# A change to a kernel

A Trainium2 kernel in raw Bass. Each change is traced through the code before it is run; then its result is given, and at the end why.

## The inputs

The reference program's inputs, by name, type and shape:

~~~text
L0_attn_x: float32 [4, 512, 128]
L0_attn_W_in: float32 [128, 128]
L0_attn_b_in: float32 [128]
L0_attn_log_A: float32 [128]
L0_attn_B_vec: float32 [128]
L0_attn_C: float32 [128, 128]
L0_attn_D: float32 [128]
L0_ffn_w_gate: float32 [352, 128]
L0_ffn_w_up: float32 [352, 128]
L0_ffn_w_down: float32 [128, 352]
L1_attn_Wq: float32 [128, 1024]
L1_attn_Wk: float32 [128, 1024]
L1_attn_Wv: float32 [128, 1024]
L1_attn_pre_proj: float32 [16, 16]
L1_attn_post_proj: float32 [16, 16]
L1_attn_mem_k: float32 [16, 16, 64]
L1_attn_mem_v: float32 [16, 16, 64]
L1_attn_Wo: float32 [1024, 128]
L1_attn_bo: float32 [128]
L1_ffn_w12: float32 [8, 256, 128]
L1_ffn_w3: float32 [8, 128, 128]
L1_ffn_shared_w1: float32 [512, 128]
L1_ffn_shared_w2: float32 [512, 128]
L1_ffn_shared_w3: float32 [128, 512]
L1_ffn_router_w: float32 [8, 128]
L1_ffn_expert_bias: float32 [8]
~~~

## The kernel

This version passes the check below. Parts that the changes do not touch are left out, as marked.

~~~python
import concourse.bass as bass
from concourse import mybir
from contextlib import ExitStack
F32 = mybir.dt.float32
I32 = mybir.dt.int32
BF16 = mybir.dt.bfloat16
ALU = mybir.AluOpType
ACT = mybir.ActivationFunctionType
AX = mybir.AxisListType
P = 128
B, T, D = 4, 512, 128
TT = T // P
FI, QB = 352, 16
FCH = [(0, 128), (128, 128), (256, 96)]
H, DH, MEM, TOPK = 16, 64, 16, 64
C = H * DH // P
NE, RH, SH = 8, 128, 4
UNITS = NE + SH
W = MEM + T
NT = [MEM + P * (t + 1) for t in range(TT)]
OFF = [sum(NT[:t]) for t in range(TT)]
STOT = sum(NT)
HEADS = B * H
TURNS = [(t, jt) for jt in range(TT) for t in range(jt, TT)]
DOWN = 2.0 ** -64
HIDDEN = -2.0 ** -4
LOW = -3e38
REST = 0x7FFFFFFF
WIN = 8
AIM = TOPK - 0.5
GAIN = 0.7
BELOW = -16.0
SAMPLE = (48, 128)
EPS = 1e-5
def mix_jobs():
    return iter(range(10))
def unit(i):
    return divmod(i, UNITS)
def mixed_layers_kernel(nc, xT, W_in, b_in, log_A, B_vec, Cm, Dv, w_gate, w_up, w_down, WqT, WkT, WvT,
                        pre, post, memkT, memvT, Wo, bo, w12T, w3T, s1T, s2T, s3T, rwT, ebias, steer, outT):
    ctx = ExitStack()
    with ctx:
        def sb(name, shape, dt=F32):
            return ctx.enter_context(nc.sbuf_tensor(name, shape, dt))
        def pb(name, cols):
            return ctx.enter_context(nc.psum_tensor(name, [P, cols], F32))
        names = {}
        def sem(name):
            if name not in names:
                names[name] = ctx.enter_context(nc.semaphore(name))
            return names[name]
        ident = sb("ident", [P, P])
# ... lines 53 to 56 left out
        earlier = sb("earlier", [P, NE, NE])
# ... lines 58 to 68 left out
        wq_s = sb("wq_s", [P, C, D])
        wk_s = sb("wk_s", [P, C, D])
        wv_s = sb("wv_s", [P, C, D])
        wo_s = sb("wo_s", [P, C, D])
        pre_s = sb("pre_s", [P, C, H])
        post_s = sb("post_s", [P, C, H])
        mk_s = sb("mk_s", [P, C, MEM])
        mv_s = sb("mv_s", [P, C, MEM])
        mixed = sb("mixed", [P, C, 4, D])
        AT = sb("AT", [P, H, D])
        G = sb("G", [P, H, MEM])
        Bw = sb("Bw", [P, H, D])
        Um = sb("Um", [P, 2, D])
        w12_s = sb("w12_s", [P, NE, 2 * RH])
        w3_s = sb("w3_s", [P, NE, D])
# ... lines 84 to 99 left out
        Y = [sb(f"Y{i}", [P, W]) for i in range(2)]
        U_st = [turned[:, 3 + i, :].rearrange("p (t d) -> p t d", t=TT) for i in range(2)]
        PT = turned[:, 0:3, :].rearrange("p i n -> p (i n)")[:, 0:P * len(TURNS)]
# ... lines 103 to 106 left out
        h_tok = [x[:, :, :].rearrange("p t n -> p (t n)")[:, 0:TT * FI].rearrange("p (t f) -> p t f", t=TT) for x in Sx + Ex]
        work = sb("work", [P, TT, W])
        qe = work[:, :, :].rearrange("p t n -> p (t n)")[:, 0:TT * FI]
        mixed_flat = mixed[:, :, :, :].rearrange("p c k d -> p (c k d)")
        def tiles_of(flat):
            return [flat[:, OFF[t]:OFF[t] + NT[t]] for t in range(TT)]
        y = [tiles_of(mixed_flat[:, STOT * i:STOT * i + STOT]) for i in range(2)]
# ... lines 114 to 124 left out
        away = sb("away", [P, TT])
        away2 = sb("away2", [P, TT])
        flips = sb("flips", [P, TT], I32)
# ... lines 128 to 141 left out
        RT = B * TT
# ... lines 143 to 154 left out
        bE = pb("bE", 512)
        bFGI = pb("bFGI", 1536)
        bF, bG, bI = (bFGI[:, 512 * i:512 * i + 512] for i in range(3))
        bH = pb("bH", 512)
# ... lines 159 to 161 left out
        octo = quad + [bE[:, :], bF, bG, bH[:, :]]
        block = ctx.enter_context(nc.Block())
        mm = nc.tensor.matmul
        loads = {
# ... lines 166 to 168 left out
                      for i, w in enumerate((w_gate, w_up))]
                     + [(wg_raw[0:96, i, 2, :], w[256:352, :]) for i, w in enumerate((w_gate, w_up))]
                     + [(wd_raw[:, :], w_down)],
            "w_qk": [(wq_s[:, :, :], WqT), (wk_s[:, :, :], WkT), (mk_s[:, :, :], memkT)]
                    + [(pre_s[64 * i:64 * i + 64, :, :], pre[i:i + 1, :, :].rearrange("a c k -> a (c k)")
                        .broadcast_to((64, C * H)).rearrange("p (c k) -> p c k", c=C)) for i in range(2)],
            "w_vo": [(wv_s[:, :, :], WvT), (wo_s[:, :, :], Wo), (mv_s[:, :, :], memvT)]
                    + [(post_s[64 * i:64 * i + 64, :, :], post[i:i + 1, :, :].rearrange("a c k -> a (c k)")
                        .broadcast_to((64, C * H)).rearrange("p (c k) -> p c k", c=C)) for i in range(2)],
            "w_moe": [(w12_s[:, :, :], w12T), (w3_s[:, :, :], w3T), (s1_s[:, :], s1T), (s2_s[:, :], s2T),
                      (s3_s[:, :, :], s3T), (rw_s[:, :], rwT), (eb_s[:, :], ebias.broadcast_to((P, NE)))],
        }
        LOADED = {k: 16 * len(v) for k, v in loads.items()}
        @block.sync
        def _(sp):
            for b in range(B):
                sp.dma_start(xr[:, b, :], xT[b, :, :]).then_inc(sem(f"x_loaded{b}"), 16)
            for key in ("w_small", "w_qk", "w_fp4", "w_vo", "w_moe"):
                for dst, src in loads[key]:
                    sp.dma_start(dst, src).then_inc(sem(key), 16)
            for b in range(B):
                sp.wait_ge(sem("out_ready"), b + 1)
                sp.dma_start(outT[b, :, :], xc[:, b, :]).then_inc(sem("stored"), 16)
            sp.wait_ge(sem("stored"), 16 * B)
        @block.tensor
        def _(pe):
            jobs = mix_jobs()
            def mix(k=1):
                for _ in range(k):
                    j = next(jobs)
                    pe.wait_ge(sem("mix_ready"), C * j + 1)
                    if j:
                        pe.wait_ge(sem("mix_copied"), j)
                    for i in range(1 if j < 9 else 2):
                        for c in range(C):
                            pe.wait_ge(sem("mix_ready"), C * j + c + 1)
                            if j < 8:
                                last = mm(bH[:, :], (wk_s if j < 4 else wv_s)[:, c, :], mixed[:, c, :, :], start=c == 0, stop=c == C - 1)
                            elif j == 8:
                                last = mm(bH[:, 0:H * MEM], wq_s[:, c, :], mixed[:, c, 0:2, :], start=c == 0, stop=c == C - 1)
                            else:
                                last = mm(bH[:, i * P:i * P + P], mixed[:, c, i, :], wo_s[:, c, :], start=c == 0, stop=c == C - 1)
                            if j < 9:
                                last.then_inc(sem("mix_used"), 1)
                    pe.drain().then_inc(sem("mix_done"), 1)
            def means(q, sequences):
                for b in sequences:
                    if q == 0:
                        pe.wait_ge(sem(f"x_loaded{b}"), 16)
                    elif q < 3:
                        pe.wait_ge(sem("res_ready"), B * (q - 1) + b + 1)
                    else:
                        pe.wait_ge(sem("sum_taken"), b + 1)
                    mm(quad[b], mean_w[:, :], xr[:, b, :], start=True, stop=True).then_inc(sem("ln_mean"), 1)
            def deviations(q):
                for b in range(B):
                    pe.wait_ge(sem("ln_sq"), B * q + b + 1)
                    for t in range(TT):
                        last = mm(quad[b][:, t:t + 1], sq[:, b, t * P:t * P + P], mean_w[:, 0:1], start=True, stop=True)
                    last.then_inc(sem("ln_var"), 1)
                for b in range(B):
                    pe.wait_ge(sem("ln_diag"), B * q + b + 1)
                    mm(quad[b], ones_w[:, :], diag[:, b, :], start=True, stop=True).then_inc(sem("ln_wide"), 1)
            pe.wait_ge(sem("const_ready"), 1)
            means(0, range(B))
            deviations(0)
            pe.wait_ge(sem("w_small"), LOADED["w_small"])
            for b in range(B):
                pe.wait_ge(sem("ln_out"), b + 1)
                mm(quad[b], win_s[:, :], xn[:, b, :], start=True, stop=True).then_inc(sem("u_done"), 1)
            mix(3)
            for b in range(B):
                pe.wait_ge(sem("scan_done"), b + 1)
                if b == 3:
                    pe.wait_ge(sem("res_ready"), 1)
                mm(octo[4 + b % 3], c_s[:, :], xc[:, b, :], start=True, stop=True).then_inc(sem("y_ssm"), 1)
            pe.wait_ge(sem("wq4_ready"), 1)
            pe.wait_ge(sem("ident_ready"), 1)
# ... lines 247 to 257 left out
                for t in range(TT):
                    last = nc.tensor.transpose(quad[b][:, t * P:t * P + P], xn[:, b, t * P:t * P + P], ident[:, :])
                last.then_inc(sem("xt_done"), 1)
            mix(1)
            for b in range(B):
                pe.wait_ge(sem("xq_ready"), b + 1)
                if b == 3:
                    pe.wait_ge(sem("xqT_copied"), 1)
                for t in range(TT):
                    last = nc.tensor.transpose(octo[4 + b % 3][:, t * P:t * P + P], xc[:, b, t * P:t * P + P], ident[:, :])
                last.then_inc(sem("xqT_done"), 1)
                if b < 2:
                    mix(1)
            def gate_up(b):
                pe.wait_ge(sem("xqT_copied"), b + 1)
                for t in range(TT):
                    i = TT * b + t
                    if i >= 2:
                        pe.wait_ge(sem("h_tok_done"), i - 1)
                    mm(quad[i % 2][:, 0:FI], sq[:, b, t * P:t * P + P], guT[:, 0, :], start=True, stop=True)
                    mm(quad[2 + i % 2][:, 0:FI], sq[:, b, t * P:t * P + P], guT[:, 1, :], start=True, stop=True).then_inc(sem("gu_done"), 1)
            gate_up(0)
            mix(1)
            for b in range(B):
                if b < B - 1:
                    gate_up(b + 1)
                    mix(1)
                pe.wait_ge(sem("hq_ready"), b + 1)
                for k, (o, n) in enumerate(FCH):
                    if b and k == 0:
# ... lines 288 to 296 left out
                last.then_inc(sem("down_done"), 1)
            means(2, (B - 1,))
            deviations(2)
            pe.wait_ge(sem("mix_copied"), 10)
            def keys(g):
                b, h = divmod(g, H)
                if g >= 4:
                    pe.wait_ge(sem("u_copied"), g - 3)
                elif g:
                    pe.wait_ge(sem("y_copied"), g)
                mm(bE[:, :], AT[:, h, :], xn[:, b, :], start=True, stop=True).then_inc(sem("y_done"), 1)
            def projected(g):
                b, h = divmod(g, H)
                pe.wait_ge(sem("y_copied"), min(g + 4, HEADS))
                for jt in range(TT):
                    done = mm(bE[:, jt * P:jt * P + P], xn[:, b, jt * P:jt * P + P], Bw[:, h, :], start=True, stop=True)
                done.then_inc(sem("projected"), 1)
            def scores(g):
# ... lines 315 to 320 left out
                for t in range(TT):
# ... lines 322 to 326 left out
                    else:
                        mm(scores_in[3][:, 0:MEM], x_t, k[:, 0:MEM], start=True, stop=True).then_inc(sem("s_done"), 1)
                        last = mm(scores_in[3][:, MEM:W], x_t, k[:, MEM:W], start=True, stop=True)
                    if t in (1, 3):
                        last.then_inc(sem("s_done"), 1)
            def turn_weights(g):
                pe.wait_ge(sem("spread_ready"), g + 1)
                for k, (t, jt) in enumerate(TURNS):
                    a = MEM + jt * P
                    last = mm(bFGI[:, k * P:k * P + P], Ex[g % 2][:, t, a:a + P], spread[:, t, :], start=True, stop=True)
                last.then_inc(sem("turned_all"), 1)
# ... lines 338 to 350 left out
            def found(g):
                pe.wait_ge(sem("pick_ready"), g + 1)
                mm(hits_in, ones_w[:, 0:1], pick[:, :, :], start=True, stop=True).then_inc(sem("hits_ready"), 1)
            def memory_values(b):
                pe.wait_ge(sem("mem_ready"), H * (b + 1))
                for i in range(2):
                    for t in range(TT):
                        last = nc.tensor.transpose(bFGI[:, i * T + t * P:i * T + t * P + P], mem_w[:, t, 8 * i:8 * i + 8, :], ident[:, :])
                last.then_inc(sem("memT_done"), 1)
                pe.wait_ge(sem("memT_copied"), b + 1)
                for i in range(2):
                    last = mm(bH[:, :], Um[:, i, :], memT[:, i, :], start=False, stop=i == 1)
                last.then_inc(sem("att_done"), 1)
# ... lines 364 to 389 left out
            def up(i):
# ... lines 391 to 401 left out
                mm(quad[i % 2], w1, xn[:, b, :], start=True, stop=True)
                mm(quad[2 + i % 2], w2, xn[:, b, :], start=True, stop=True).then_inc(sem("mo_up"), 1)
                if u == SH - 2:
                    pe.wait_ge(sem("gates_ready"), b + 1)
# ... lines 406 to 420 left out
        @block.scalar
        def _(act):
            cp = ACT.Copy
            jobs = mix_jobs()
            def mix_copy(k=1):
                for _ in range(k):
                    j = next(jobs)
                    act.wait_ge(sem("mix_done"), j + 1)
                    four = bH[:, :].rearrange("p (h d) -> p h d", h=4)
                    if j < 4:
                        last = nc.scalar.activation(AT[:, 4 * j:4 * j + 4, :], four, cp, scale=float(DH) ** -0.5)
                    elif j < 8:
                        last = nc.scalar.activation(Bw[:, 4 * j - 16:4 * j - 12, :], four, cp)
                    elif j == 8:
                        last = nc.scalar.activation(G[:, :, :], bH[:, 0:H * MEM].rearrange("p (h m) -> p h m", h=H), cp, scale=float(DH) ** -0.5)
                    else:
                        last = nc.scalar.activation(Um[:, :, :], bH[:, 0:2 * P].rearrange("p (i d) -> p i d", i=2), cp)
                    last.then_inc(sem("mix_copied"), 1)
            def squares(q, sequences):
                for b in sequences:
                    act.wait_ge(sem("ln_xc"), B * q + b + 1)
                    nc.scalar.activation(sq[:, b, :], xc[:, b, :], ACT.Square).then_inc(sem("ln_sq"), 1)
            def diagonals(q):
                for b in range(B):
                    act.wait_ge(sem("ln_inv"), B * q + b + 1)
                    nc.scalar.activation(rstd[:, TT * b:TT * b + TT], rstd[:, TT * b:TT * b + TT], ACT.Sqrt)
                    act.drain()
                    for t in range(TT):
                        last = nc.scalar.activation(diag[:, b, t * P:t * P + P], ident[:, :], cp, scale=rstd[:, TT * b + t:TT * b + t + 1])
                    last.then_inc(sem("ln_diag"), 1)
            act.wait_ge(sem("ident_ready"), 1)
            squares(0, range(B))
            diagonals(0)
            act.wait_ge(sem("w_small"), LOADED["w_small"])
            nc.scalar.activation(negA[:, :], vecs[:, 1:2], ACT.Exp).then_inc(sem("expA"), 1)
            act.wait_ge(sem("bB_ready"), 1)
            for b in range(B):
                act.wait_ge(sem("u_done"), b + 1)
                nc.scalar.activation(sq[:, b, :], quad[b], ACT.Identity, scale=vecs[:, 2:3], bias=bB[:, :]).then_inc(sem("scan_in_ready"), 1)
            mix_copy(3)
            act.wait_ge(sem("w4_turned"), 1)
            for i in range(2):
                nc.scalar.activation(guT[:, i, :], quad[i][:, 0:FI], cp)
# ... lines 464 to 468 left out
            for b in range(B):
                act.wait_ge(sem("xt_done"), b + 1)
                nc.scalar.activation(xc[:, b, :], quad[b], cp).then_inc(sem("x_tok_ready"), 1)
            mix_copy(1)
            for b in range(B):
                act.wait_ge(sem("xqT_done"), b + 1)
                nc.scalar.activation(sq[:, b, :], octo[4 + b % 3], cp).then_inc(sem("xqT_copied"), 1)
                if b < 2:
                    mix_copy(1)
            def silus(b):
                for i in range(TT * b, TT * b + TT):
                    act.wait_ge(sem("gu_done"), i + 1)
                    nc.scalar.activation(hsilu[:, i % 2, :], quad[i % 2][:, 0:FI], ACT.Silu).then_inc(sem("hsilu_ready"), 1)
            silus(0)
            mix_copy(1)
            for b in range(B):
                if b < B - 1:
                    silus(b + 1)
                    mix_copy(1)
                for k, (o, n) in enumerate(FCH):
                    act.wait_ge(sem("hqT_done"), 3 * b + k + 1)
                    nc.scalar.activation(hqT[0:n, b % 2, k, :], octo[4 + k][0:n, :], cp).then_inc(sem("hqT_copied"), 1)
            squares(2, range(B))
            diagonals(2)
            def key_copy(g):
                act.wait_ge(sem("y_done"), g + 1)
                if g >= 2:
                    act.wait_ge(sem("s_done"), 3 * (g - 1))
                nc.scalar.activation(Y[g % 2][:, MEM:W], bE[:, :], cp).then_inc(sem("y_copied"), 1)
            def first_tally(g):
                act.wait_ge(sem("fetched"), TT * (g + 1))
                act.wait_ge(sem("thr0_ready"), g + 1)
                for t in range(2, TT):
                    last = nc.scalar.activation(unread[1][:, OFF[t]:OFF[t] + NT[t]], Sx[g % 2][:, t, 0:NT[t]], ACT.Sign, bias=cf[g % 2][:, 0, t:t + 1],
                                                accum_out=above[:, t:t + 1])
                last.then_inc(sem("tallied0_last"), 1)
            def tally(g):
                act.wait_ge(sem("nthr1_ready"), g + 1)
                for t in range(TT):
                    last = nc.scalar.activation(unread[0][:, OFF[t]:OFF[t] + NT[t]], Sx[g % 2][:, t, 0:NT[t]], ACT.Sign, bias=nthr[g % 2][0][:, t:t + 1],
                                                accum_out=signs[:, t:t + 1])
                last.then_inc(sem("tallied"), 1)
            def count(g):
                act.wait_ge(sem("nthr2_ready"), g + 1)
                for t in range(TT):
                    last = nc.scalar.activation(unread[2][:, OFF[t]:OFF[t] + NT[t]], Sx[g % 2][:, t, 0:NT[t]], ACT.Sign, bias=nthr[g % 2][1][:, t:t + 1],
                                                accum_out=over[g % 2][:, t:t + 1])
                last.then_inc(sem("counted"), 1)
            def weigh(g):
                if g >= 2:
                    act.wait_ge(sem("turned_all"), g - 1)
                    act.wait_ge(sem("mem_ready"), g - 1)
                act.wait_ge(sem("nmax_ready"), g + 1)
                for t in range(TT):
                    nc.scalar.activation(Ex[g % 2][:, t, 0:NT[t]], Sx[g % 2][:, t, 0:NT[t]], ACT.Exp,
                                         bias=nmax[g % 2][:, t:t + 1], scale=1 / DOWN).then_inc(sem("exp_done"), 1)
            def turned_copy(g):
                act.wait_ge(sem("turned_all"), g + 1)
                if g:
                    act.wait_ge(sem("pv_done"), g)
                nc.scalar.activation(PT, bFGI[:, 0:P * len(TURNS)], cp).then_inc(sem("pt_copied"), 1)
            def value_copy(g):
                act.wait_ge(sem("projected"), g + 1)
                if g >= 2:
                    act.wait_ge(sem("pv_done"), g - 1)
                nc.scalar.activation(U_st[g % 2], bE[:, :].rearrange("p (t d) -> p t d", t=TT), cp).then_inc(sem("u_copied"), 1)
            def memory_copies(b):
                act.wait_ge(sem("memT_done"), b + 1)
                nc.scalar.activation(memT, bFGI[:, 0:2 * T].rearrange("p (i n) -> p i n", i=2), cp).then_inc(sem("memT_copied"), 1)
# ... lines 538 to 570 left out
        def _(dve):
            V = nc.vector
# ... lines 573 to 600 left out
            def centre(q, sequences):
                for b in sequences:
                    dve.wait_ge(sem("ln_mean"), B * q + b + 1)
                    V.tensor_tensor(xc[:, b, :], xr[:, b, :], quad[b], ALU.subtract).then_inc(sem("ln_xc"), 1)
            def scale(q):
                for b in range(B):
                    r = rstd[:, TT * b:TT * b + TT]
                    dve.wait_ge(sem("ln_var"), B * q + b + 1)
                    V.tensor_scalar(r, quad[b][:, 0:TT], EPS, None, ALU.add)
                    dve.drain()
                    V.reciprocal(r, r).then_inc(sem("ln_inv"), 1)
                for b in range(B):
                    dve.wait_ge(sem("ln_wide"), B * q + b + 1)
                    V.tensor_tensor(xn[:, b, :], xc[:, b, :], quad[b], ALU.mult).then_inc(sem("ln_out"), 1)
            centre(0, range(B))
            scale(0)
            dve.wait_ge(sem("w_small"), LOADED["w_small"])
# ... lines 618 to 627 left out
            dve.wait_ge(sem("w_fp4"), LOADED["w_fp4"])
# ... lines 629 to 643 left out
            def down_add(b):
                dve.wait_ge(sem("down_done"), b + 1)
                V.tensor_tensor(xr[:, b, :], xr[:, b, :], bE[:, :], ALU.add).then_inc(sem("res_ready"), 1)
# ... lines 647 to 659 left out
            dve.wait_ge(sem("w_moe"), LOADED["w_moe"])
            dve.wait_ge(sem("masks_ready"), 1)
            def free_for_fetch(g):
                if g >= 2:
                    dve.wait_ge(sem("exp_done"), TT * (g - 1))
                    dve.wait_ge(sem("counted"), g - 1)
            def fetch(g, tiles):
                for t in tiles:
                    if t != 1:
                        dve.wait_ge(sem("s_done"), 3 * g + (1, 0, 2, 3)[t])
                    V.tensor_tensor_reduce(out=Sx[g % 2][:, t, 0:NT[t]], in0=scores_in[t], in1=causal[:, W - NT[t]:W], scale=DOWN, scalar=LOW,
                                           op0=ALU.add, op1=ALU.max, accum_out=rmax[g % 2][:, t:t + 1]).then_inc(sem("fetched"), 1)
            def measure_first(g):
                dve.wait_ge(sem("fetched"), TT * g + 1)
                V.tensor_reduce(size[g % 2][:, 0:1], Sx[g % 2][:, 0, MEM:MEM + SAMPLE[0]], AX.X, ALU.add, apply_absolute_value=True)
            def measure_others(g):
                dve.wait_ge(sem("fetched"), TT * g + 4)
                V.tensor_reduce(size[g % 2][:, 1:TT], Sx[g % 2][:, 1:TT, MEM:MEM + SAMPLE[1]], AX.X, ALU.add,
                                apply_absolute_value=True).then_inc(sem("sized"), 1)
            def tally(g):
                dve.wait_ge(sem("thr0_ready"), g + 1)
                for t in range(2):
                    last = V.tensor_scalar(unread[1][:, OFF[t]:OFF[t] + NT[t]], Sx[g % 2][:, t, 0:NT[t]], cf[g % 2][:, 0, t:t + 1], 0.0, ALU.is_ge, ALU.add,
                                           accum_out=above[:, t:t + 1])
                last.then_inc(sem("tallied0"), 1)
            def flip(g):
                dve.wait_ge(sem("counted"), g + 1)
                V.tensor_tensor(away[:, :], over[g % 2][:, :], steer_s[:, 5, :], ALU.add).then_inc(sem("away_ready"), 1)
                dve.wait_ge(sem("away_ready"), g + 1)
                V.tensor_scalar(flips[:, :], away[:, :].bitcast(I32), REST, None, ALU.bitwise_or).then_inc(sem("flips_ready"), 1)
                dve.wait_ge(sem("flips_ready"), g + 1)
                for t in (3, 2, 1, 0):
                    dve.wait_ge(sem("y_ready"), TT * g + 4 - t)
                    V.tensor_scalar(near[t].bitcast(I32), y[g % 2][t].bitcast(I32), flips[:, t:t + 1], None, ALU.bitwise_xor).then_inc(sem("flipped"), 1)
            def nearest(g, tiles):
                for t in tiles:
                    dve.wait_ge(sem("flipped"), TT * g + 4 - t)
                    last = V.max(top[:, t, :], near[t])
                last.then_inc(sem("topped"), 1)
            def read_hits(g):
                dve.wait_ge(sem("hits_ready"), g + 1)
                with nc.allow_low_precision(reason="whole numbers up to 512"):
                    V.tensor_reduce(hits[:, TT:TT + 1], hits_in[:, :, 0:WIN], AX.XY, ALU.add).then_inc(sem("hits_added"), 1)
                    V.tensor_reduce(hits[:, 0:TT], hits_in, AX.X, ALU.add).then_inc(sem("hits_read"), 1)
# ... lines 704 to 736 left out
            def keep(g):
                for t in range(TT):
                    dve.wait_ge(sem("exp_done"), TT * g + t + 1)
                    V.scalar_tensor_tensor(Ex[g % 2][:, t, 0:NT[t]], y[g % 2][t], yk[:, t:t + 1], Ex[g % 2][:, t, 0:NT[t]],
                                           ALU.is_ge, ALU.mult, accum_out=rsum[:, t:t + 1]).then_inc(sem("kept"), 1)
                dve.wait_ge(sem("kept"), TT * (g + 1))
                V.reciprocal(rinv[g % 2][:, :], rsum[:, :]).then_inc(sem("p_ready"), 1)
            def take_sum(b):
                dve.wait_ge(sem("att_done"), b + 1)
                V.scalar_tensor_tensor(xr[:, b, :], bH[:, :], vecs[:, 4:5], xr[:, b, :], ALU.add, ALU.add).then_inc(sem("sum_taken"), 1)
            def pick_tops(g):
                dve.wait_ge(sem("topped"), 2 * g + 2)
                V.tensor_tensor(picked_top[:, :, :], pick[:, :, 0:WIN], top[:, :, :], ALU.mult).then_inc(sem("top_picked"), 1)
            def add_tops(g):
                dve.wait_ge(sem("top_picked"), g + 1)
                V.tensor_reduce(vk[:, :], picked_top[:, :, :], AX.X, ALU.add).then_inc(sem("vk_ready"), 1)
            def last_kept(g):
                dve.wait_ge(sem("vk_ready"), g + 1)
                V.tensor_tensor(yk[:, :].bitcast(I32), vk[:, :].bitcast(I32), flips[:, :], ALU.bitwise_xor).then_inc(sem("yk_ready"), 1)
# ... lines 756 to 808 left out
            def weigh_experts(b):
                rows = slice(TT * b, TT * b + TT)
                V.scalar_tensor_tensor(gate[:, :, :], rank[:, :, :], 2.0, score[:, rows, :], ALU.is_lt, ALU.mult)
                dve.drain()
                high, middle, low = (gates[:, rows, NE * i:NE * i + NE] for i in range(3))
                V.tensor_copy(high, gate[:, :, :])
                dve.drain()
                V.tensor_tensor(gate[:, :, :], gate[:, :, :], high, ALU.subtract)
                dve.drain()
                V.tensor_copy(middle, gate[:, :, :])
                dve.drain()
                V.tensor_tensor(low, gate[:, :, :], middle, ALU.subtract).then_inc(sem("gates_ready"), 1)
            dve.wait_ge(sem("score_ready"), 1)
            def add_out(b):
                dve.wait_ge(sem("mo_down"), UNITS * (b + 1))
                V.tensor_tensor(xc[:, b, :], xr[:, b, :], octo[6 + b % 2], ALU.add).then_inc(sem("out_ready"), 1)
            for i in range(B * UNITS):
                b, u = unit(i)
# ... lines 827 to 844 left out
        @block.gpsimd
        def _(pool):
            Gp = nc.gpsimd
            Gp.memset(ident[:, :], 0.0)
            Gp.memset(causal[:, :], 0.0)
            Gp.memset(earlier[:, :, :], 1.0)
            Gp.memset(onehot[:, :, :], 0.0)
# ... lines 852 to 861 left out
                pool.drain()
            Gp.tensor_copy(ident_h[:, :], ident[:, :])
            pool.drain().then_inc(sem("masks_ready"), 1)
            for j in mix_jobs():
                if j == 0:
                    for key in ("w_qk", "w_vo"):
                        pool.wait_ge(sem(key), LOADED[key])
                for c in range(C):
                    if j:
                        pool.wait_ge(sem("mix_used"), C * (j - 1) + c + 1)
                    if j < 8:
                        w, m = ((wq_s, pre_s), (wo_s, post_s))[j // 4]
                        heads = m[:, c, 4 * (j % 4):4 * (j % 4) + 4]
                        last = Gp.tensor_tensor(mixed[:, c, :, :], w[:, c, :].unsqueeze(1).broadcast_to((P, 4, D)),
                                         heads.unsqueeze(2).broadcast_to((P, 4, D)), ALU.mult)
                    else:
                        w, m = ((mk_s, pre_s), (mv_s, post_s))[j - 8]
                        last = Gp.tensor_tensor(mixed[:, c, 0:2, :].rearrange("p i (h m) -> p (i h) m", m=MEM), w[:, c, :].unsqueeze(1).broadcast_to((P, H, MEM)),
                                         m[:, c, :].unsqueeze(2).broadcast_to((P, H, MEM)), ALU.mult)
                    last.then_inc(sem("mix_ready"), 1)
            pool.wait_ge(sem("mix_copied"), 10)
            def stage_memory_keys(g):
                if g >= 2:
                    pool.wait_ge(sem("s_done"), 3 * (g - 1))
                Gp.tensor_copy(Y[g % 2][:, 0:MEM], G[:, g % H, :]).then_inc(sem("g_staged"), 1)
            def first_threshold(g):
                ph = g % 2
                pool.wait_ge(sem("sized"), g + 1)
                if g >= 2:
                    pool.wait_ge(sem("counted"), g - 1)
                Gp.tensor_tensor(cf[ph][:, :, :], size[ph][:, :].unsqueeze(1).broadcast_to((P, 5, TT)), steer_s[:, 0:5, :],
                                 ALU.mult).then_inc(sem("thr0_ready"), 1)
                Gp.tensor_scalar(nmax[ph][:, :], rmax[ph][:, :], -1 / DOWN, None, ALU.mult).then_inc(sem("nmax_ready"), 1)
            def second_threshold(g):
                ph = g % 2
                pool.wait_ge(sem("tallied0"), g + 1)
                pool.wait_ge(sem("tallied0_last"), g + 1)
                Gp.tensor_tensor(moved[:, :], above[:, :], cf[ph][:, 2, :], ALU.mult)
                pool.drain()
                Gp.tensor_tensor(nthr[ph][0][:, :], moved[:, :], cf[ph][:, 1, :], ALU.add).then_inc(sem("nthr1_ready"), 1)
                pool.drain()
                Gp.tensor_tensor(cf[ph][:, 4, :], nthr[ph][0][:, :], cf[ph][:, 4, :], ALU.add)
            def third_threshold(g):
                ph = g % 2
                pool.wait_ge(sem("tallied"), g + 1)
                Gp.tensor_tensor(moved[:, :], signs[:, :], cf[ph][:, 3, :], ALU.mult)
                pool.drain()
                Gp.tensor_tensor(nthr[ph][1][:, :], moved[:, :], cf[ph][:, 4, :], ALU.add)
                pool.drain().then_inc(sem("nthr2_ready"), 1)
            def shift(g):
                ph = g % 2
                if g >= 2:
                    pool.wait_ge(sem("kept"), TT * (g - 1))
                for t in (3, 2, 1, 0):
                    Gp.tensor_tensor(y[ph][t], Sx[ph][:, t, 0:NT[t]], nthr[ph][1][:, t:t + 1].broadcast_to((P, NT[t])), ALU.add).then_inc(sem("y_ready"), 1)
            def pick_last(g):
                pool.wait_ge(sem("away_ready"), g + 1)
                Gp.tensor_tensor(away2[:, :], away[:, :], away[:, :], ALU.mult)
                pool.drain()
                Gp.tensor_tensor(pick[:, :, :], odd2[:, :].unsqueeze(1).broadcast_to((P, TT, 2 * WIN)),
                                 away2[:, :].unsqueeze(2).broadcast_to((P, TT, 2 * WIN)), ALU.subtract)
                pool.drain()
                Gp.tensor_scalar(pick[:, :, :], pick[:, :, :], 0.0, None, ALU.is_equal).then_inc(sem("pick_ready"), 1)
            def spread_scale(g):
                b, h = divmod(g, H)
                r = rinv[g % 2]
                pool.wait_ge(sem("p_ready"), g + 1)
                if g:
                    pool.wait_ge(sem("turned_all"), g)
                Gp.tensor_tensor(spread[:, :, :], ident[:, :].unsqueeze(1).broadcast_to((P, TT, P)),
                                 r[:, :].unsqueeze(2).broadcast_to((P, TT, P)), ALU.mult).then_inc(sem("spread_ready"), 1)
                if h == 0 and b:
                    pool.wait_ge(sem("memT_done"), b)
                Gp.tensor_tensor(mem_w[:, :, h, :], Ex[g % 2][:, :, 0:MEM], r[:, :].unsqueeze(2).broadcast_to((P, TT, MEM)), ALU.mult).then_inc(sem("mem_ready"), 1)
# ... lines 936 to 977 left out
def kernel(**inputs):
# ... lines 979 to 982 left out
    def col(x):
        return x.reshape(-1, 1)
    def chunked(w):
        return w.reshape(-1, P, w.shape[1]).transpose(1, 0, 2)
    def by_half(w):
        return w.reshape(C, 2, H).transpose(1, 0, 2)
    def mem(m):
        return m.transpose(0, 2, 1).reshape(C, P, MEM).transpose(1, 0, 2)
    arrays = {
        "xT": a["L0_attn_x"].transpose(0, 2, 1), "W_in": a["L0_attn_W_in"], "b_in": col(a["L0_attn_b_in"]),
        "log_A": col(a["L0_attn_log_A"]), "B_vec": col(a["L0_attn_B_vec"]), "C": a["L0_attn_C"], "D": col(a["L0_attn_D"]),
        "w_gate": a["L0_ffn_w_gate"], "w_up": a["L0_ffn_w_up"], "w_down": a["L0_ffn_w_down"],
        "WqT": chunked(a["L1_attn_Wq"].T), "WkT": chunked(a["L1_attn_Wk"].T), "WvT": chunked(a["L1_attn_Wv"].T),
        "pre": by_half(a["L1_attn_pre_proj"]), "post": by_half(a["L1_attn_post_proj"].T),
        "memkT": mem(a["L1_attn_mem_k"]), "memvT": mem(a["L1_attn_mem_v"]), "Wo": chunked(a["L1_attn_Wo"]), "bo": col(a["L1_attn_bo"]),
        "w12T": a["L1_ffn_w12"].transpose(2, 0, 1), "w3T": a["L1_ffn_w3"].transpose(2, 0, 1),
        "s1T": a["L1_ffn_shared_w1"].T, "s2T": a["L1_ffn_shared_w2"].T, "s3T": chunked(a["L1_ffn_shared_w3"].T),
# ... lines 1000 to 1004 left out
    for name, v in arrays.items():
        v = np.ascontiguousarray(v)
        feeds[f"in_{name}"] = v
        args.append(nc.dram_tensor(f"in_{name}", v.shape, mybir.dt.from_np(v.dtype), kind="ExternalInput").ap())
    args.append(nc.dram_tensor("outT", (B, D, T), F32, kind="ExternalOutput").ap())
# ... lines 1010 to 1013 left out
~~~

## The check

Each version is built for the chip and then run in the instruction-level simulator with its race detector on. The run must end, and the outputs must be finite and agree with the reference within bounds. A version can fail by a data race, a semaphore race, a deadlock, NaN or inf, wrong values, a read of memory that it has not written, or a refusal by the build. The simulator fills memory that was never written with NaN and refuses most reads of bytes that still belong to an earlier tile.

## Change 1, to the kernel above

~~~diff
--- before.py
+++ after.py
@@ -14,6 +14,9 @@
 FCH = [(0, 128), (128, 128), (256, 96)]
 H, DH, MEM, TOPK = 16, 64, 16, 64
 C = H * DH // P
+HD = D + MEM
+PART = P // H
+PAIRS = P // PART * HD
 NE, RH, SH = 8, 128, 4
 UNITS = NE + SH
 W = MEM + T
@@ -33,7 +36,10 @@
 SAMPLE = (48, 128)
 EPS = 1e-5
 def mix_jobs():
-    return iter(range(10))
+    for i in range(2):
+        for lo in range(0, PAIRS, 512):
+            yield i, lo, min(PAIRS, lo + 512)
+    yield 2, 0, 2 * D
 def unit(i):
     return divmod(i, UNITS)
 def mixed_layers_kernel(nc, xT, W_in, b_in, log_A, B_vec, Cm, Dv, w_gate, w_up, w_down, WqT, WkT, WvT,
@@ -70,14 +76,17 @@
         wk_s = sb("wk_s", [P, C, D])
         wv_s = sb("wv_s", [P, C, D])
         wo_s = sb("wo_s", [P, C, D])
-        pre_s = sb("pre_s", [P, C, H])
-        post_s = sb("post_s", [P, C, H])
+        spread_heads = [sb(f"spread_heads{i}", [P, P]) for i in range(2)]
         mk_s = sb("mk_s", [P, C, MEM])
         mv_s = sb("mv_s", [P, C, MEM])
-        mixed = sb("mixed", [P, C, 4, D])
-        AT = sb("AT", [P, H, D])
-        G = sb("G", [P, H, MEM])
-        Bw = sb("Bw", [P, H, D])
+        mixed = sb("mixed", [P, 2 * PAIRS])
+        turned_heads = [mixed[:, PAIRS * i:PAIRS * i + PAIRS] for i in range(2)]
+        per_head = [sb(f"per_head{i}", [P, H, HD]) for i in range(2)]
+        AT, G = per_head[0][:, :, 0:D], per_head[0][:, :, D:HD]
+        Bw, UmT = per_head[1][:, :, 0:D], per_head[1][:, :, D:HD]
+        um_turned = sb("um_turned", [P, H, MEM])
+        heads_store = [nc.dram_tensor(f"heads_store{i}", [P, H * HD], F32, kind="Internal").ap() for i in range(2)]
+        mixed_store = [nc.dram_tensor(f"mixed_store{i}", [P, PAIRS], F32, kind="Internal").ap() for i in range(2)]
         Um = sb("Um", [P, 2, D])
         w12_s = sb("w12_s", [P, NE, 2 * RH])
         w3_s = sb("w3_s", [P, NE, D])
@@ -107,7 +116,7 @@
         h_tok = [x[:, :, :].rearrange("p t n -> p (t n)")[:, 0:TT * FI].rearrange("p (t f) -> p t f", t=TT) for x in Sx + Ex]
         work = sb("work", [P, TT, W])
         qe = work[:, :, :].rearrange("p t n -> p (t n)")[:, 0:TT * FI]
-        mixed_flat = mixed[:, :, :, :].rearrange("p c k d -> p (c k d)")
+        mixed_flat = mixed[:, :]
         def tiles_of(flat):
             return [flat[:, OFF[t]:OFF[t] + NT[t]] for t in range(TT)]
         y = [tiles_of(mixed_flat[:, STOT * i:STOT * i + STOT]) for i in range(2)]
@@ -169,12 +178,9 @@
                       for i, w in enumerate((w_gate, w_up))]
                      + [(wg_raw[0:96, i, 2, :], w[256:352, :]) for i, w in enumerate((w_gate, w_up))]
                      + [(wd_raw[:, :], w_down)],
-            "w_qk": [(wq_s[:, :, :], WqT), (wk_s[:, :, :], WkT), (mk_s[:, :, :], memkT)]
-                    + [(pre_s[64 * i:64 * i + 64, :, :], pre[i:i + 1, :, :].rearrange("a c k -> a (c k)")
-                        .broadcast_to((64, C * H)).rearrange("p (c k) -> p c k", c=C)) for i in range(2)],
-            "w_vo": [(wv_s[:, :, :], WvT), (wo_s[:, :, :], Wo), (mv_s[:, :, :], memvT)]
-                    + [(post_s[64 * i:64 * i + 64, :, :], post[i:i + 1, :, :].rearrange("a c k -> a (c k)")
-                        .broadcast_to((64, C * H)).rearrange("p (c k) -> p c k", c=C)) for i in range(2)],
+            "w_qk": [(wq_s[:, :, :], WqT), (wk_s[:, :, :], WkT), (mk_s[:, :, :], memkT)],
+            "w_vo": [(wv_s[:, :, :], WvT), (wo_s[:, :, :], Wo), (mv_s[:, :, :], memvT)],
+            "w_mix": [(spread_heads[i][H * k:H * k + H, H * k:H * k + H], w) for i, w in enumerate((pre, post)) for k in range(PART)],
             "w_moe": [(w12_s[:, :, :], w12T), (w3_s[:, :, :], w3T), (s1_s[:, :], s1T), (s2_s[:, :], s2T),
                       (s3_s[:, :, :], s3T), (rw_s[:, :], rwT), (eb_s[:, :], ebias.broadcast_to((P, NE)))],
         }
@@ -183,34 +189,64 @@
         def _(sp):
             for b in range(B):
                 sp.dma_start(xr[:, b, :], xT[b, :, :]).then_inc(sem(f"x_loaded{b}"), 16)
-            for key in ("w_small", "w_qk", "w_fp4", "w_vo", "w_moe"):
+            for key in ("w_small", "w_qk", "w_fp4", "w_vo", "w_mix", "w_moe"):
+                if key == "w_mix":
+                    sp.wait_ge(sem("heads_zeroed"), 1)
                 for dst, src in loads[key]:
                     sp.dma_start(dst, src).then_inc(sem(key), 16)
+            for i in range(2):
+                sp.wait_ge(sem("heads_copied"), 5 * i + 5)
+                sp.dma_start(heads_store[i], per_head[i][:, :, :].rearrange("p h n -> p (h n)")).then_inc(sem(f"heads_stored{i}"), 16)
+            for i in range(2):
+                sp.wait_ge(sem(f"heads_stored{i}"), 16)
+                for k in range(PART):
+                    rows = slice(H * k, H * k + H)
+                    sp.dma_start(turned_heads[i][rows, :].rearrange("p (s n) -> p s n", n=HD),
+                                 heads_store[i][rows, :].rearrange("s (h n) -> h s n", n=HD)).then_inc(sem(f"heads_turned{i}"), 16)
+            for i in range(2):
+                sp.wait_ge(sem("mix_copied"), 5 * i + 5)
+                sp.dma_start(mixed_store[i], turned_heads[i]).then_inc(sem(f"mix_stored{i}"), 16)
+                sp.wait_ge(sem(f"mix_stored{i}"), 16)
+                for k in range(PART):
+                    rows = slice(H * k, H * k + H)
+                    sp.dma_start(per_head[i][rows, :, :], mixed_store[i][rows, :].rearrange("h (s n) -> s h n", n=HD)).then_inc(sem(f"mix_back{i}"), 16)
             for b in range(B):
                 sp.wait_ge(sem("out_ready"), b + 1)
                 sp.dma_start(outT[b, :, :], xc[:, b, :]).then_inc(sem("stored"), 16)
             sp.wait_ge(sem("stored"), 16 * B)
         @block.tensor
         def _(pe):
-            jobs = mix_jobs()
+            jobs = enumerate(mix_jobs())
+            def head_products(i):
+                pe.wait_ge(sem(("w_qk", "w_vo")[i]), LOADED[("w_qk", "w_vo")[i]])
+                left, right, kept = ((wk_s, wq_s, mk_s), (wv_s, wo_s, mv_s))[i]
+                for k in range(4):
+                    if i:
+                        pe.wait_ge(sem("heads_copied"), k + 1 if k else 5)
+                    for j in range(4):
+                        c, half = divmod(4 * k + j, 2)
+                        rows = slice(DH * half, DH * half + DH)
+                        last = mm(octo[4 + k][:, j * D:j * D + D], left[rows, c, :], right[rows, c, :], start=True, stop=True)
+                    last.then_inc(sem("heads_done"), 1)
+                pe.wait_ge(sem("heads_copied"), 5 * i + 1)
+                for h in range(H):
+                    c, half = divmod(h, 2)
+                    rows = slice(DH * half, DH * half + DH)
+                    last = mm(octo[4][:, h * MEM:h * MEM + MEM], right[rows, c, :], kept[rows, c, :], start=True, stop=True)
+                last.then_inc(sem("heads_done"), 1)
             def mix(k=1):
                 for _ in range(k):
-                    j = next(jobs)
-                    pe.wait_ge(sem("mix_ready"), C * j + 1)
-                    if j:
-                        pe.wait_ge(sem("mix_copied"), j)
-                    for i in range(1 if j < 9 else 2):
-                        for c in range(C):
-                            pe.wait_ge(sem("mix_ready"), C * j + c + 1)
-                            if j < 8:
-                                last = mm(bH[:, :], (wk_s if j < 4 else wv_s)[:, c, :], mixed[:, c, :, :], start=c == 0, stop=c == C - 1)
-                            elif j == 8:
-                                last = mm(bH[:, 0:H * MEM], wq_s[:, c, :], mixed[:, c, 0:2, :], start=c == 0, stop=c == C - 1)
-                            else:
-                                last = mm(bH[:, i * P:i * P + P], mixed[:, c, i, :], wo_s[:, c, :], start=c == 0, stop=c == C - 1)
-                            if j < 9:
-                                last.then_inc(sem("mix_used"), 1)
-                    pe.drain().then_inc(sem("mix_done"), 1)
+                    j, (i, lo, hi) = next(jobs)
+                    pe.wait_ge(sem("mix_copied" if j else "w_mix"), j if j else LOADED["w_mix"])
+                    if i == 2:
+                        pe.wait_ge(sem("um_gathered"), 1)
+                        for a in range(2):
+                            last = nc.tensor.transpose(bH[:, a * P:a * P + P], um_turned[:, 8 * a:8 * a + 8, :], ident[:, :])
+                    else:
+                        if lo == 0:
+                            pe.wait_ge(sem(f"heads_turned{i}"), 16 * PART)
+                        last = mm(bH[:, 0:hi - lo], spread_heads[i][:, :], turned_heads[i][:, lo:hi], start=True, stop=True)
+                    last.then_inc(sem("mix_done"), 1)
             def means(q, sequences):
                 for b in sequences:
                     if q == 0:
@@ -236,7 +272,9 @@
             for b in range(B):
                 pe.wait_ge(sem("ln_out"), b + 1)
                 mm(quad[b], win_s[:, :], xn[:, b, :], start=True, stop=True).then_inc(sem("u_done"), 1)
-            mix(3)
+            head_products(0)
+            head_products(1)
+            pe.wait_ge(sem("heads_copied"), 10)
             for b in range(B):
                 pe.wait_ge(sem("scan_done"), b + 1)
                 if b == 3:
@@ -258,7 +296,7 @@
                 for t in range(TT):
                     last = nc.tensor.transpose(quad[b][:, t * P:t * P + P], xn[:, b, t * P:t * P + P], ident[:, :])
                 last.then_inc(sem("xt_done"), 1)
-            mix(1)
+            mix(2)
             for b in range(B):
                 pe.wait_ge(sem("xq_ready"), b + 1)
                 if b == 3:
@@ -267,7 +305,7 @@
                     last = nc.tensor.transpose(octo[4 + b % 3][:, t * P:t * P + P], xc[:, b, t * P:t * P + P], ident[:, :])
                 last.then_inc(sem("xqT_done"), 1)
                 if b < 2:
-                    mix(1)
+                    mix(2 - b)
             def gate_up(b):
                 pe.wait_ge(sem("xqT_copied"), b + 1)
                 for t in range(TT):
@@ -281,7 +319,8 @@
             for b in range(B):
                 if b < B - 1:
                     gate_up(b + 1)
-                    mix(1)
+                if b < 2:
+                    mix(2)
                 pe.wait_ge(sem("hq_ready"), b + 1)
                 for k, (o, n) in enumerate(FCH):
                     if b and k == 0:
@@ -297,7 +336,9 @@
                 last.then_inc(sem("down_done"), 1)
             means(2, (B - 1,))
             deviations(2)
-            pe.wait_ge(sem("mix_copied"), 10)
+            mix(1)
+            pe.wait_ge(sem("mix_copied"), 11)
+            pe.wait_ge(sem("mix_back0"), 16 * PART)
             def keys(g):
                 b, h = divmod(g, H)
                 if g >= 4:
@@ -421,18 +462,21 @@
         @block.scalar
         def _(act):
             cp = ACT.Copy
-            jobs = mix_jobs()
+            jobs = enumerate(mix_jobs())
+            def head_copies(i):
+                for k in range(4):
+                    act.wait_ge(sem("heads_done"), 5 * i + k + 1)
+                    nc.scalar.activation(per_head[i][:, 4 * k:4 * k + 4, 0:D], octo[4 + k].rearrange("p (h d) -> p h d", h=4), cp).then_inc(sem("heads_copied"), 1)
+                act.wait_ge(sem("heads_done"), 5 * i + 5)
+                nc.scalar.activation(per_head[i][:, :, D:HD], octo[4][:, 0:H * MEM].rearrange("p (h m) -> p h m", h=H), cp).then_inc(sem("heads_copied"), 1)
             def mix_copy(k=1):
                 for _ in range(k):
-                    j = next(jobs)
+                    j, (i, lo, hi) = next(jobs)
                     act.wait_ge(sem("mix_done"), j + 1)
-                    four = bH[:, :].rearrange("p (h d) -> p h d", h=4)
-                    if j < 4:
-                        last = nc.scalar.activation(AT[:, 4 * j:4 * j + 4, :], four, cp, scale=float(DH) ** -0.5)
-                    elif j < 8:
-                        last = nc.scalar.activation(Bw[:, 4 * j - 16:4 * j - 12, :], four, cp)
-                    elif j == 8:
-                        last = nc.scalar.activation(G[:, :, :], bH[:, 0:H * MEM].rearrange("p (h m) -> p h m", h=H), cp, scale=float(DH) ** -0.5)
+                    if i == 0:
+                        last = nc.scalar.activation(turned_heads[0][:, lo:hi], bH[:, 0:hi - lo], cp, scale=float(DH) ** -0.5)
+                    elif i == 1:
+                        last = nc.scalar.activation(turned_heads[1][:, lo:hi], bH[:, 0:hi - lo], cp)
                     else:
                         last = nc.scalar.activation(Um[:, :, :], bH[:, 0:2 * P].rearrange("p (i d) -> p i d", i=2), cp)
                     last.then_inc(sem("mix_copied"), 1)
@@ -457,7 +501,8 @@
             for b in range(B):
                 act.wait_ge(sem("u_done"), b + 1)
                 nc.scalar.activation(sq[:, b, :], quad[b], ACT.Identity, scale=vecs[:, 2:3], bias=bB[:, :]).then_inc(sem("scan_in_ready"), 1)
-            mix_copy(3)
+            head_copies(0)
+            head_copies(1)
             act.wait_ge(sem("w4_turned"), 1)
             for i in range(2):
                 nc.scalar.activation(guT[:, i, :], quad[i][:, 0:FI], cp)
@@ -469,12 +514,12 @@
             for b in range(B):
                 act.wait_ge(sem("xt_done"), b + 1)
                 nc.scalar.activation(xc[:, b, :], quad[b], cp).then_inc(sem("x_tok_ready"), 1)
-            mix_copy(1)
+            mix_copy(2)
             for b in range(B):
                 act.wait_ge(sem("xqT_done"), b + 1)
                 nc.scalar.activation(sq[:, b, :], octo[4 + b % 3], cp).then_inc(sem("xqT_copied"), 1)
                 if b < 2:
-                    mix_copy(1)
+                    mix_copy(2 - b)
             def silus(b):
                 for i in range(TT * b, TT * b + TT):
                     act.wait_ge(sem("gu_done"), i + 1)
@@ -484,12 +529,14 @@
             for b in range(B):
                 if b < B - 1:
                     silus(b + 1)
-                    mix_copy(1)
+                if b < 2:
+                    mix_copy(2)
                 for k, (o, n) in enumerate(FCH):
                     act.wait_ge(sem("hqT_done"), 3 * b + k + 1)
                     nc.scalar.activation(hqT[0:n, b % 2, k, :], octo[4 + k][0:n, :], cp).then_inc(sem("hqT_copied"), 1)
             squares(2, range(B))
             diagonals(2)
+            mix_copy(1)
             def key_copy(g):
                 act.wait_ge(sem("y_done"), g + 1)
                 if g >= 2:
@@ -845,6 +892,9 @@
         @block.gpsimd
         def _(pool):
             Gp = nc.gpsimd
+            for w in spread_heads:
+                last = Gp.memset(w[:, :], 0.0)
+            last.then_inc(sem("heads_zeroed"), 1)
             Gp.memset(ident[:, :], 0.0)
             Gp.memset(causal[:, :], 0.0)
             Gp.memset(earlier[:, :, :], 1.0)
@@ -862,24 +912,9 @@
                 pool.drain()
             Gp.tensor_copy(ident_h[:, :], ident[:, :])
             pool.drain().then_inc(sem("masks_ready"), 1)
-            for j in mix_jobs():
-                if j == 0:
-                    for key in ("w_qk", "w_vo"):
-                        pool.wait_ge(sem(key), LOADED[key])
-                for c in range(C):
-                    if j:
-                        pool.wait_ge(sem("mix_used"), C * (j - 1) + c + 1)
-                    if j < 8:
-                        w, m = ((wq_s, pre_s), (wo_s, post_s))[j // 4]
-                        heads = m[:, c, 4 * (j % 4):4 * (j % 4) + 4]
-                        last = Gp.tensor_tensor(mixed[:, c, :, :], w[:, c, :].unsqueeze(1).broadcast_to((P, 4, D)),
-                                         heads.unsqueeze(2).broadcast_to((P, 4, D)), ALU.mult)
-                    else:
-                        w, m = ((mk_s, pre_s), (mv_s, post_s))[j - 8]
-                        last = Gp.tensor_tensor(mixed[:, c, 0:2, :].rearrange("p i (h m) -> p (i h) m", m=MEM), w[:, c, :].unsqueeze(1).broadcast_to((P, H, MEM)),
-                                         m[:, c, :].unsqueeze(2).broadcast_to((P, H, MEM)), ALU.mult)
-                    last.then_inc(sem("mix_ready"), 1)
-            pool.wait_ge(sem("mix_copied"), 10)
+            for i in range(2):
+                pool.wait_ge(sem(f"mix_back{i}"), 16 * PART)
+            Gp.tensor_copy(um_turned[:, :, :], UmT).then_inc(sem("um_gathered"), 1)
             def stage_memory_keys(g):
                 if g >= 2:
                     pool.wait_ge(sem("s_done"), 3 * (g - 1))
@@ -984,8 +1019,6 @@
         return x.reshape(-1, 1)
     def chunked(w):
         return w.reshape(-1, P, w.shape[1]).transpose(1, 0, 2)
-    def by_half(w):
-        return w.reshape(C, 2, H).transpose(1, 0, 2)
     def mem(m):
         return m.transpose(0, 2, 1).reshape(C, P, MEM).transpose(1, 0, 2)
     arrays = {
@@ -993,7 +1026,7 @@
         "log_A": col(a["L0_attn_log_A"]), "B_vec": col(a["L0_attn_B_vec"]), "C": a["L0_attn_C"], "D": col(a["L0_attn_D"]),
         "w_gate": a["L0_ffn_w_gate"], "w_up": a["L0_ffn_w_up"], "w_down": a["L0_ffn_w_down"],
         "WqT": chunked(a["L1_attn_Wq"].T), "WkT": chunked(a["L1_attn_Wk"].T), "WvT": chunked(a["L1_attn_Wv"].T),
-        "pre": by_half(a["L1_attn_pre_proj"]), "post": by_half(a["L1_attn_post_proj"].T),
+        "pre": a["L1_attn_pre_proj"], "post": a["L1_attn_post_proj"].T,
         "memkT": mem(a["L1_attn_mem_k"]), "memvT": mem(a["L1_attn_mem_v"]), "Wo": chunked(a["L1_attn_Wo"]), "bo": col(a["L1_attn_bo"]),
         "w12T": a["L1_ffn_w12"].transpose(2, 0, 1), "w3T": a["L1_ffn_w3"].transpose(2, 0, 1),
         "s1T": a["L1_ffn_shared_w1"].T, "s2T": a["L1_ffn_shared_w2"].T, "s3T": chunked(a["L1_ffn_shared_w3"].T),
~~~

### Trace

1. The diff, hunk by hunk.
- Constants: `HD` = 144, `PART` = 128 // 16 = 8, `PAIRS` = `P // PART * HD` = 16 × 144 = 2304.
- `mix_jobs`: for i = 0, 1, lo = 0, 512, 1024, 1536, 2048 (last piece 256 wide), then `(2, 0, 256)`; 11 jobs.
- Buffers: `pre_s`, `post_s` go; new `spread_heads` 2 × [128, 128], `mixed` [128, 4608], `per_head` 2 × [128, 16, 144] holding `AT`, `G`, `Bw`, `UmT`, `um_turned`, DRAM `heads_store`, `mixed_store`.
- `mixed_flat` becomes `mixed[:, :]`.
- Loads: new `w_mix`, 16 DMAs onto diagonal 16 × 16 blocks.
- SP: waits `heads_zeroed`, two DRAM round trips (`heads_stored`, `heads_turned`, `mix_stored`, `mix_back`).
- PE: new `head_products` into `octo[4..7]`; `mix` rewritten into `bH`; call counts change; waits `mix_copied` 11, `mix_back0`.
- ACT: `head_copies`, `mix_copy` rewritten, call counts change.
- Pool: memsets of `spread_heads`; mixing loop removed; `um_turned` copy.
- Host: `pre`, `post` passed as 16 × 16.

2. Space and views. Per partition the removed `mixed`, `AT`, `G`, `Bw`, `pre_s`, `post_s` held 16384 + 8192 + 1024 + 8192 + 1024 = 34816 bytes. The new ones hold 18432 + 18432 + 1024 + 1024 = 38912. Growth is 4096 bytes; the total cannot be formed, since allocations are left out. `y` needs 2 × STOT = 2 × (144 + 272 + 400 + 528) = 2688 columns of 4608, which fits.

3. Job counts. PE: `mix(2)`, `mix(2)` and `mix(1)` in the transpose loop, `mix(1)` after `gate_up(0)`, `mix(2)` twice, `mix(1)`: 2 + 3 + 1 + 4 + 1 = 11. ACT makes the same calls at the matching places, also 11. `mix_copied` 5 ends i = 0, 10 ends i = 1, 11 ends `Um`, as the SP and PE waits expect. `heads_done` and `heads_copied` each rise 5 per i, ending at 10.

4. Can the waits form a cycle? SP issues `w_moe`, then waits `heads_copied` 5 and 10, which need `w_qk`, `w_vo` and the first PE and ACT work. Job 0 waits `w_mix` (256) and `heads_turned0` (128), both reachable. Job 10 waits `mix_copied` 10 and `um_gathered`; Pool gives that after `mix_back0` and `mix_back1` reach 128, which SP issues after `mix_copied` 10. ACT reaches job 9 inside the `b == 1` trip. `masks_ready` is raised before Pool blocks. The printed chain runs forward only.

5. Bank reuse in `head_products`. `octo[4..7]` are `bE`, `bF`, `bG`, `bH`. For i = 0, k = 0..3 fill one bank each; the memory products into `octo[4]` wait `heads_copied` 1, the copy of k = 0. For i = 1, k = 0 waits 5 (the memory copy out of `octo[4]`), k = 1, 2, 3 wait 2, 3, 4, and the memory products wait 6. ACT waits `heads_done` 5i + k + 1, raised by the last matmul of the bank; matmuls complete in program order on TensorE. `pe.wait_ge(sem("heads_copied"), 10)` guards the later `y_ssm` matmuls into `octo[4 + b % 3]`. PE against ACT is ordered throughout.

6. Do the matmuls inside one bank agree with each other? The line is `mm(octo[4 + k][:, j * D:j * D + D], left[rows, c, :], right[rows, c, :], start=True, stop=True)` with `c, half = divmod(4 * k + j, 2)` and `rows = slice(DH * half, DH * half + DH)`. For i = 0, k = 0:
- j = 0: c 0, partitions 0–63, `bE` columns 0–127.
- j = 1: c 0, partitions 64–127, `bE` columns 128–255.
- j = 2: c 1, partitions 0–63, columns 256–383.
- j = 3: c 1, partitions 64–127, columns 384–511.
The contraction is 64 deep, where the removed code used `[:, c, :]` with all 128 partitions. The Trainium skill, TensorE: Matmul & The Clock Gate, states that the row of the tile position comes from where the operands start in SBUF, and that matmuls in distinct row groups run concurrently, starting a few nanoseconds apart. So j = 0 sits on row tile 0 and j = 1 on row tile 64.

7. Each of these outputs has 128 partitions (the stationary operand has `D` = 128 columns), so both write all four quadrants of the same 2 KiB bank. The Trainium skill, PSUM — Partial Sum Buffer, states that different row tiles may not access one bank at the same time, that software has to synchronise them, and that two such writes of one tiling mode into one bank × quadrant raise the collision error; a different address in the bank does not help. What stands between j = 0 and j = 1? The j loop holds no `wait_ge` and no `pe.drain()`; `last.then_inc(sem("heads_done"), 1)` comes only after j = 3. In-order start and end does not make one matmul finish before the next begins. The pair is an unordered bank conflict in `bE`, issued on every schedule, and repeats for k = 1..3, for i = 1, and for the 16 memory products into `octo[4][:, h * MEM:h * MEM + MEM]`, where `half` alternates with h.

8. Written-bits. Every such matmul has `start=True, stop=True` on its own columns; a later start clears bits, not data, and nothing accumulates, so values alone would survive.

9. `spread_heads`. Two Pool memsets, `heads_zeroed` on the second. Each core serves the same partitions in order, and the second completes only when all eight cores are done, so both tensors are zero before SP issues `w_mix`. PE waits for all 256 at job 0. The `w_mix` writes touch disjoint blocks.

10. Round trips. `heads_store[i]` is written after `heads_copied` 5i + 5 and read after `heads_stored{i}` 16. `turned_heads[i]` is fully written by 8 DMAs of 16 rows × 2304 and awaited at 128. The in-place copy of job j writes `lo:hi` after `mix_done` j + 1, and job j + 1 reads other columns after `mix_copied`. `mix_back{i}` overwrites `per_head[i]` after SP itself waited `heads_stored{i}`. All SBUF-side patterns keep partitions in dim 0.

11. Readers after the round trip. `keys` reads `AT` after `mix_back0` 128. `projected` reads `Bw` with no direct wait on `mix_back1`, but job 10 waited `um_gathered`, raised after Pool waited for both. Pool lost `mix_copied` 10, yet `mix_back1` follows it through SP, so `stage_memory_keys` and the `shift` writes into `mixed` come late enough.

12. Values. `left^T right` per head gives [key dim, query dim] with memory columns indexed by query dim on the partitions, matching the old `AT` and `G`; the block-diagonal `pre` mixes source head into target head, with the scale kept. `UmT` transposed by 8 heads × 16 gives the old `Um` layout.

13. `bH` is now first used by `mix(2)` right after `xt_done`; whether lines 247–257 and 464–468 use that bank is left out, so nothing is concluded there.

14. Weighing. Counts, cycles, DMA ordering and layouts close on printed lines. One fault is certain on every schedule: the alternating row tiles writing one PSUM bank in `head_products(0)`, first at k = 0, j = 0 and j = 1 in `bE`. It comes before any of the round trips, and the space total stays unknown but grows little. The forecast is a failure by a PSUM bank conflict, counted as a data race.

Verdict before the run: it fails with a data race (chance of passing: 14 in 100).

### Result

The version failed with a data race.

~~~text
PsumBankConflict: PSUM bank conflict (core 0): PE WRITE(bE) and the earlier PE WRITE(bE) both use PSUM bank 3, partitions 0-31, and nothing orders them: the earlier instruction is PE instruction #29 and engine PE is only synchronized with PE instructions through #24. PSUM collision: two Tensor Engine matmuls from different row tiles (stationary operands at SBUF partitions 0 and 64, tiling mode 64x128) write the same PSUM bank quadrant (partitions 0-127 and 0-127) without ordering. The PE array runs different row tiles of one tiling mode concurrently; on trn2 this is NRT error 1004 (PSUM_COLLISION) at 4 or more fp32 columns per matmul and silently wrong sums at 1-2 columns.
Prior Instruction I-201 :  PE Matmult wait:S[w_qk]>=48 out=[dt.float32@bE_set:[[512, 128], [1, 128]]] in=[dt.float32@wq_s_set:[[1024, 64], [1, 128]], dt.float32@wk_s_set:[[1024, 64], [1, 128]]] start_tensor_calc=True stop_tensor_calc=True tile_size=(64, 128) tile_position=(0, 0) 
Current Instruction I-202 :  PE Matmult out=[dt.float32@bE_set+128:[[512, 128], [1, 128]]] in=[dt.float32@wq_s_set+65536:[[1024, 64], [1, 128]], dt.float32@wk_s_set+65536:[[1024, 64], [1, 128]]] start_tensor_calc=True stop_tensor_calc=True tile_size=(64, 128) tile_position=(64, 0) 
  Fi
~~~

## Trying a fix

Steps 6 and 7 found this: `I-201` and `I-202` are j = 0 and j = 1 of k = 0 in `head_products(0)`, stationary partitions 0 and 64, both writing `bE`, bank 3. The message breaks off at "Fi". Each bank's two halves need a drain between them, memory products included.

~~~diff
--- before.py
+++ after.py
@@ -224,5 +224,7 @@
                     if i:
                         pe.wait_ge(sem("heads_copied"), k + 1 if k else 5)
-                    for j in range(4):
+                    for j in (0, 2, 1, 3):
+                        if j == 1:
+                            pe.drain()
                         c, half = divmod(4 * k + j, 2)
                         rows = slice(DH * half, DH * half + DH)
@@ -230,5 +232,7 @@
                     last.then_inc(sem("heads_done"), 1)
                 pe.wait_ge(sem("heads_copied"), 5 * i + 1)
-                for h in range(H):
+                for h in (*range(0, H, 2), *range(1, H, 2)):
+                    if h == 1:
+                        pe.drain()
                     c, half = divmod(h, 2)
                     rows = slice(DH * half, DH * half + DH)
~~~

Each bank now takes all row-tile-0 writes, a drain, then all row-tile-64 writes; reuse of a bank already waits for `heads_copied`. Columns and semaphore counts stay, and `last` is still the final matmul, j = 3 or h = 15. No space is added. The remaining risk is a fault in the DRAM round trips or the left-out lines that the first message hid; the traced chains there look closed, so a pass is likely. Chance of passing: 80 in 100.

The patched version produced NaN or inf.

~~~text
NonfiniteError: mixed has 1 nan elements, 0.001953125%
~~~

### A second try, on top of the first

The bank fault is gone; this one was hidden. One NaN is 0.001953125% of 51200 = 128 × 400, a t = 2 tile in `mixed`. `near` likely lies there, in left-out lines. `flip` XORs `y` with `REST` or all ones, so a `y` of exactly 0.0 becomes a NaN pattern. The change forms `AT` by other sums, so rounding likely made one score equal its threshold. `Sign` then adds 0, which makes `away` even and matches no odd square. The repair tried here keeps `y` off zero and counts the equal score as above. `shift` adds 2^-120, absorbed by ordinary differences; `flip` turns an even `away` into the next odd number and leaves odd ones alone. `shift` is the printed writer of `y` for every tile. Two equal scores in one row stay uncovered.

~~~diff
--- before.py
+++ after.py
@@ -736,5 +736,9 @@
             def flip(g):
                 dve.wait_ge(sem("counted"), g + 1)
-                V.tensor_tensor(away[:, :], over[g % 2][:, :], steer_s[:, 5, :], ALU.add).then_inc(sem("away_ready"), 1)
+                V.tensor_tensor(away[:, :], over[g % 2][:, :], steer_s[:, 5, :], ALU.add)
+                dve.drain()
+                V.tensor_scalar(away[:, :], away[:, :], -0.5, 25165824.0, ALU.add, ALU.add)
+                dve.drain()
+                V.tensor_scalar(away[:, :], away[:, :], -25165824.0, 1.0, ALU.add, ALU.add).then_inc(sem("away_ready"), 1)
                 dve.wait_ge(sem("away_ready"), g + 1)
                 V.tensor_scalar(flips[:, :], away[:, :].bitcast(I32), REST, None, ALU.bitwise_or).then_inc(sem("flips_ready"), 1)
@@ -953,5 +957,7 @@
                     pool.wait_ge(sem("kept"), TT * (g - 1))
                 for t in (3, 2, 1, 0):
-                    Gp.tensor_tensor(y[ph][t], Sx[ph][:, t, 0:NT[t]], nthr[ph][1][:, t:t + 1].broadcast_to((P, NT[t])), ALU.add).then_inc(sem("y_ready"), 1)
+                    Gp.tensor_tensor(y[ph][t], Sx[ph][:, t, 0:NT[t]], nthr[ph][1][:, t:t + 1].broadcast_to((P, NT[t])), ALU.add)
+                    pool.drain()
+                    Gp.tensor_scalar(y[ph][t], y[ph][t], 2.0 ** -120, None, ALU.add).then_inc(sem("y_ready"), 1)
             def pick_last(g):
                 pool.wait_ge(sem("away_ready"), g + 1)
~~~

A zero in `y` becomes 2^-120, whose flipped pattern is finite and the largest of its sign, and the odd `away` lets `pick` select it. Near 25165824 fp32 steps by 2, so odd values return unchanged. Drains order the in-place steps, and `y_ready` and `away_ready` keep their counts. The main risks are that `near` or the parity of `steer` differs in left-out lines, or that a left-out path writes `y` itself; a pass is somewhat likelier than not. Chance of passing: 60 in 100.

The patched version passed the check.

The passing run confirms that the drains order the two row tiles, which cures the bank fault and gives up the overlap of the halves in each bank. It does not prove the second cause: the place of `near` and the values of `steer` and `odd2` are guessed at from left-out lines, and the `shift` and `flip` hunks were not run apart. Two equal scores in a row stay open. The patched version was not run on a chip.

## Why change 1 failed

For the bank, the deciding rule is from the Trainium skill, PSUM — Partial Sum Buffer: different row tiles of one tiling mode may not write one bank × quadrant together, whatever their columns. The kernel before the change was safe because each of its mixing matmuls contracted over all 128 partitions, which is one row tile. By that page the chip would be harmed (not run): at 128 and 16 columns, above the threshold of 4, the run raises error 1004.

For the NaN, the rule is one of bit patterns. An XOR that turns over every exponent and mantissa bit makes a zero of either sign a NaN, and `flip` does that to each `y`. No printed line kept a score apart from its threshold before the change either, so that version likely passed only because its sums met no such case. The passing run agrees with this reading, but no run printed a zero in `y`.

The trace in hindsight. Step 13 is false in calling `mix(2)` the first use of `bH`: `head_products` writes `octo[7]`, which is `bH`, at k = 3 for both i, and `head_copies` reads it, before any `mix` call. Step 4 is loose in one clause: SP issues the `mix_back0` DMAs after `mix_copied` 5, and only those of `mix_back1` after 10. Neither bore on the verdict, which steps 6 and 7 decided. The repeats named in step 7, the 16 memory products included, were never run without order, since the check stopped at the first pair; the patched version puts a drain into each. Step 2 left the space total open and step 13 the use of `bH` in left-out lines; the build accepted the space, and the patched version passed with its `mix` calls unchanged. Steps 12 and 14 looked at layouts and the value of each product, not at how new rounding meets `flip`; the NaN showed only once the bank fault was gone.

To carry over. When a change slices matmul operands to fewer than 128 partitions at different start partitions, list the PSUM bank and quadrants that each row tile writes; two row tiles of one tiling mode in one bank × quadrant need separate banks or a wait or drain between them, even on disjoint columns. When it also reorders sums, ask what later bit tricks do to an exact zero.
